# A change to a kernel

A Trainium2 kernel in raw Bass for eight cores. Each change is traced through the code before it is run; then its result is given, and at the end why.

## The inputs

From the reference program:

~~~python
kernel_name = 'mk_seq_preln_d1_jaxref_2048_8f7751'
def setup_inputs(seed: int = 0):
    np.random.seed(seed)
    _w = jnp.asarray
    def _L0_attn_setup():
        import jax, jax.numpy as jnp
        import numpy as np
        D_MODEL = 2048
        N_HEADS = 16
        HEAD_DIM = D_MODEL // N_HEADS
        LN_EPS = 1e-06
        NEG_INF = float('-inf')
        def _layernorm_scale_only(x, scale):
            mean = jnp.mean(x, axis=-1, keepdims=True)
            var = jnp.var(x, axis=-1, keepdims=True)
            return (x - mean) * jax.lax.rsqrt(var + LN_EPS) * scale
        key = jax.random.key(seed)
        ks = jax.random.split(key, 4)
        B, S = (2, 2048)
        x = jax.random.normal(ks[0], (B, S, D_MODEL), dtype=jnp.float32)
        Wqkv = jax.random.normal(ks[1], (D_MODEL, 3 * D_MODEL), dtype=jnp.float32) * 0.02
        q_ln_scale = jnp.ones((D_MODEL,), dtype=jnp.float32)
        k_ln_scale = jnp.ones((D_MODEL,), dtype=jnp.float32)
        out_W = jax.random.normal(ks[2], (D_MODEL, D_MODEL), dtype=jnp.float32) * 0.02
        return {'x': x, 'Wqkv': Wqkv, 'q_ln_scale': q_ln_scale, 'k_ln_scale': k_ln_scale, 'out_W': out_W}
    _L0_attn_in = _L0_attn_setup()
    def _L0_ffn_setup():
        import jax, jax.numpy as jnp
        import numpy as np
        DIM = 2048
        HID = 5632
        ZERO_POINT = 128.0
        def _qlinear(x, wq, scale):
            W = (wq.astype(jnp.float32) - ZERO_POINT) * scale[:, None]
            return jnp.einsum('bsd,hd->bsh', x, W)
        key = jax.random.key(seed)
        ks = jax.random.split(key, 7)
        B, S = (4, 2048)
        sg = jax.random.uniform(ks[1], (HID,)) * (0.02 / np.sqrt(DIM)) + 0.0001
        su = jax.random.uniform(ks[3], (HID,)) * (0.02 / np.sqrt(DIM)) + 0.0001
        sd = jax.random.uniform(ks[5], (DIM,)) * (0.02 / np.sqrt(HID)) + 0.0001
        return {'x': jax.random.normal(ks[0], (B, S, DIM), dtype=jnp.float32), 'wq_gate': jax.random.randint(ks[2], (HID, DIM), 0, 256, dtype=jnp.int32), 's_gate': sg, 'wq_up': jax.random.randint(ks[4], (HID, DIM), 0, 256, dtype=jnp.int32), 's_up': su, 'wq_down': jax.random.randint(ks[6], (DIM, HID), 0, 256, dtype=jnp.int32), 's_down': sd}
    _L0_ffn_in = _L0_ffn_setup()
    _d = {
        "L0_attn_x": _L0_attn_in["x"],
        "L0_attn_Wqkv": _L0_attn_in["Wqkv"],
        "L0_attn_q_ln_scale": _L0_attn_in["q_ln_scale"],
        "L0_attn_k_ln_scale": _L0_attn_in["k_ln_scale"],
        "L0_attn_out_W": _L0_attn_in["out_W"],
        "L0_ffn_wq_gate": _L0_ffn_in["wq_gate"],
        "L0_ffn_s_gate": _L0_ffn_in["s_gate"],
        "L0_ffn_wq_up": _L0_ffn_in["wq_up"],
        "L0_ffn_s_up": _L0_ffn_in["s_up"],
        "L0_ffn_wq_down": _L0_ffn_in["wq_down"],
        "L0_ffn_s_down": _L0_ffn_in["s_down"],
    }
    _x0 = _d["L0_attn_x"]
    _d["L0_attn_x"] = jax.random.normal(jax.random.fold_in(jax.random.key(seed), 1), (16, 2048, 2048), dtype=_x0.dtype)
    del _x0
    return _d
~~~

## The kernel

This version passes the check below. Parts that the changes do not touch are left out, as marked.

~~~python
import numpy as np
from contextlib import ExitStack
import concourse.bass as bass
import concourse.mybir as mybir
from concourse.bass_utils import run_bass_kernel_spmd
F32 = mybir.dt.float32
BF16 = mybir.dt.bfloat16
I32 = mybir.dt.int32
I8 = mybir.dt.int8
AF = mybir.ActivationFunctionType
ALU = mybir.AluOpType
AX = mybir.AxisListType
NCORES = 8
B, S, D = 16, 2048, 2048
BL = B // NCORES
T = BL * S
NT = T // 128
HID = 5632
NHC = HID // 128
NH = 16
E3 = 3 * D
EPS1 = 1e-5
# ... lines 23 to 29 stand in the diff
        self.ap = ap
    def at(self, off_b, shape, dtype):
        n = DT_SIZE[dtype]
        for x in shape[1:]:
            n *= x
        assert off_b % 64 == 0 and off_b + n <= ARENA_B, (off_b, n)
        v = self.ap[:, off_b:off_b + n].bitcast(dtype)
        if len(shape) == 2:
            return v
        if len(shape) == 3:
            return v.rearrange("p (a b) -> p a b", a=shape[1])
        raise ValueError(shape)
class Chain:
    def __init__(self, e, sem):
        self.e, self.sem, self.n, self.seen = e, sem, 0, 0
    def done(self, ins):
        self.n += 1
        ins.then_inc(self.sem, 1)
        return self.n
# ... lines 49 to 53 left out
STEPS = []
# ... lines 55 to 65 left out
GSTEP = 128
LAG = 5
NSLOT = GSTEP + LAG + 2
def interleave(grp):
    slots = NSLOT if grp < 3 else 0
    t = 0
    for j in range(4 * NHC):
        while t < slots and t * 150 < 2 * 150 + j * NSLOT:
# ... lines 74 to 79 stand in the diff
    nc = bass.Bass("TRN2", target_bir_lowering=False)
    X = nc.dram_tensor("k_x", [BL, S, D], F32, kind="ExternalInput").ap()
    WQKV = nc.dram_tensor("k_wqkv", [D, E3], F32, kind="ExternalInput").ap()
    QG = nc.dram_tensor("k_qg", [128, 16], F32, kind="ExternalInput").ap()
    KG = nc.dram_tensor("k_kg", [128, 16], F32, kind="ExternalInput").ap()
    WO = nc.dram_tensor("k_wo", [D, D], F32, kind="ExternalInput").ap()
    WG = nc.dram_tensor("k_wg", [NHC, 128, D], I32, kind="ExternalInput").ap()
    SG = nc.dram_tensor("k_sg", [128, NHC], F32, kind="ExternalInput").ap()
    WU = nc.dram_tensor("k_wu", [NHC, 128, D], I32, kind="ExternalInput").ap()
# ... lines 89 to 93 left out
    scr_qT = nc.dram_tensor("k_scr_qt", [BL, 16, 128, S], BF16, kind="Internal").ap()
    scr_kT = nc.dram_tensor("k_scr_kt", [BL, 16, 128, S], BF16, kind="Internal").ap()
    scr_v = nc.dram_tensor("k_scr_v", [BL, NH, 128, 16, 128], BF16, kind="Internal").ap()
    scr_cT = nc.dram_tensor("k_scr_ct", [BL, 16, 128, S], BF16, kind="Internal").ap()
    scr_xp = nc.dram_tensor("k_scr_xp", [T, D], F32, kind="Internal").ap()
    scr_wo = nc.dram_tensor("k_scr_wo", [128, 16, D], BF16, kind="Internal").ap()
    scr_wg = nc.dram_tensor("k_scr_wg", [NHC, 128, D], BF16, kind="Internal").ap()
    scr_wu = nc.dram_tensor("k_scr_wu", [NHC, 128, D], BF16, kind="Internal").ap()
    scr_tT = nc.dram_tensor("k_scr_tt", [NHC, 128, T], BF16, kind="Internal").ap()
    with ExitStack() as ctx:
        ident_bf = ctx.enter_context(nc.sbuf_tensor("k_identb", [128, 128], BF16))
        cmask = ctx.enter_context(nc.sbuf_tensor("k_cmask", [128, 128], BF16))
        vecs = ctx.enter_context(nc.sbuf_tensor("k_vecs", [128, 240], F32))
        smalls = ctx.enter_context(nc.sbuf_tensor("k_smalls", [128, 64], F32))
        stats = ctx.enter_context(nc.sbuf_tensor("k_stats", [128, 128], F32))
        arena_t = ctx.enter_context(nc.sbuf_tensor("k_arena", [128, ARENA_B], I8))
        psA_t = ctx.enter_context(nc.psum_tensor("k_psA", [128, 2048], F32))
        psB_t = ctx.enter_context(nc.psum_tensor("k_psB", [128, 2048], F32))
        A = Arena(arena_t[:, :])
        psA = psA_t[:, :]
        psB = psB_t[:, :]
        psAB = [psA, psB]
        qg_sb = vecs[:, 0:16]
        kg_sb = vecs[:, 16:32]
        g_sb = vecs[:, 32:48]
# ... lines 119 to 122 left out
        pmax = [smalls[:, 16 + i:17 + i] for i in range(4)]
        negmax = [smalls[:, 20 + i:21 + i] for i in range(4)]
# ... lines 125 to 128 left out
        one = smalls[:, 38:39]
        xst = [stats[:, 0:24], stats[:, 24:48]]
        qst = [stats[:, 48:72], stats[:, 72:96]]
        xmv = [stats[:, 96:98], stats[:, 98:100]]
# ... lines 133 to 135 left out
        xrs = [stats[:, 108:109], stats[:, 109:110]]
        qrs = [stats[:, 110:111], stats[:, 111:112]]
        qnm = [stats[:, 112:113], stats[:, 113:114]]
        def sem(name):
            return ctx.enter_context(nc.semaphore("s_" + name))
        s_dve = sem("dve")
        s_const, s_vld, s_vcp = sem("const"), sem("vld"), sem("vcp")
        s_xld, s_ht, s_hst = ([sem(n + "%d" % i) for i in range(3)] for n in ("xld", "ht", "hst"))
# ... lines 144 to 151 stand in the diff
        s_qg, s_sc, s_neg, s_ex, s_rz, s_pn, s_cx, s_cev = (
            sem(n) for n in ("qg", "sc", "neg", "ex", "rz", "pn", "cx", "cev"))
        s_wo32, s_wo, s_wost = sem("wo32"), sem("wo"), sem("wost")
        s_cld, s_x2ld, s_xpst, s_h2t = (
            [sem(n + "0"), sem(n + "1")] for n in ("cld", "x2ld", "xpst", "h2t"))
        s_omm, s_xp, s_ovar, s_osq, s_oh = (sem(n) for n in ("omm", "xp", "ovar", "osq", "oh"))
# ... lines 158 to 163 stand in the diff
        s_ddq, s_dmm, s_dev = sem("ddq"), sem("dmm"), sem("dev")
        wr_sb = [A.at(68 * KB, [128, 16, 2048], BF16), A.at(4 * KB, [128, 16, 2048], BF16)]
        hT_t = [A.at(o * KB, [128, 16, 128], BF16) for o in (132, 136, 140)]
        xa = [A.at(o * KB, [128, D], F32) for o in (144, 152, 160)]
        h_bf = [A.at(168 * KB, [128, D], BF16), A.at(172 * KB, [128, D], BF16)]
        tp_ps = [t.bitcast(BF16).rearrange("p (c t) -> p c t", c=16)
                 for t in (psB[:, 0:1024], psB[:, 1024:2048], psA[:, 0:1024])]
        q_bf = [A.at(176 * KB, [128, D], BF16), A.at(180 * KB, [128, D], BF16)]
# ... lines 172 to 196 stand in the diff
        tT_t = [A.at(106 * KB, [128, NHC, 512], BF16), A.at(0, [128, NHC, 512], BF16)]
        xp_t = [A.at(194 * KB, [128, 512], F32), A.at(196 * KB, [128, 512], F32)]
        y_t = [A.at(198 * KB, [128, 512], F32), A.at(200 * KB, [128, 512], F32)]
# ... lines 200 to 226 stand in the diff
            e.wait_ge(s_cst[0], 256 * (grp + 1))
            e.wait_ge(s_cst[1], 256 * (grp + 1))
        def wait_proj_done(e, grp):
            e.wait_ge(s_omm, 32 * (grp + 1))
# ... lines 231 to 253 left out
        def sync_program(e):
# ... lines 255 to 268 left out
            def qk_transpose(n):
                e.wait_ge(s_qn, n + 1)
                if n >= 2:
                    e.wait_ge(s_qst[n % 2], 16 * (n // 2))
                e.dma_start_transpose(out=qkT_stage[n % 2], in_=q_bf[n % 2]).then_inc(s_qt[n % 2], 16)
            for i in range(3):
                x_load(i)
# ... lines 276 to 310 stand in the diff
                    e.wait_ge(s_xpst[i % 2], 16 * (i // 2))
                e.dma_start(out=xpa[i // 8][i % 2], in_=X[s, t0:t0 + 128, :]).then_inc(s_x2ld[i % 2], 16)
            def h2_transpose(i):
# ... lines 314 to 323 stand in the diff
                proj_loads(8 * grp + 1)
                if grp:
                    e.wait_ge(s_wost, 16)
                    for p in range(4):
                        e.wait_ge(s_gu, 88 * grp - 12 + 3 * p)
# ... lines 329 to 335 stand in the diff
                    if i % 8 < 6:
                        proj_loads(i + 2)
# ... lines 338 to 365 left out
        def gpsimd_program(e):
# ... lines 367 to 400 left out
            def dequantise(u):
                e.wait_ge(s_ild[u % 2], 16 * (u // 2 + 1))
                if u >= 2:
                    e.wait_ge(s_ist[u % 2], 16 * (u // 2))
                e.tensor_scalar(out=gu_bf[u % 2], in0=gu_i32[u % 2], scalar1=-128.0, scalar2=one,
# ... lines 406 to 430 stand in the diff
                e.wait_ge(s_ex, PIECES_TO[k])
# ... lines 432 to 438 stand in the diff
                    q_gamma(NH * grp)
                if t % 8 == 6 and t < GSTEP - 8:
# ... lines 441 to 446 stand in the diff
                e.wait_ge(s_mu, 2 * n + 2)
# ... lines 448 to 459 stand in the diff
                    e.wait_ge(s_xp, 4 * i + 4)
                    e.dma_start(out=scr_xp[s * S + t0:s * S + t0 + 128, :], in_=xpa[grp][i % 2]
                                ).then_inc(s_xpst[i % 2], 16)
                for kind, j in interleave(grp):
                    if kind == "slot":
                        slot(grp + 1, j)
                        continue
# ... lines 467 to 472 stand in the diff
                e.wait_ge(s_dev, m + 1)
                e.dma_start(out=Y[i // 16, (i % 16) * 128:(i % 16 + 1) * 128, q * 512:(q + 1) * 512],
                            in_=y_t[m % 2]).then_inc(s_y[m % 2], 16)
        def tensor_program(e):
            e.wait_ge(s_const, 2)
            def qkv_tile(n, d):
# ... lines 479 to 485 left out
                for es in range(4):
                    ins = e.matmul(psAB[n % 2][:, es * 512:(es + 1) * 512], hT_t[n % 3][:, d, :],
# ... lines 488 to 490 left out
            for i in range(3):
                e.wait_ge(s_xh, i + 1)
                for d in range(16):
                    ins = e.transpose(tp_ps[i][:, d, :], h_bf[i % 2][:, d * 128:(d + 1) * 128], ident_bf[:, :])
                ins.then_inc(s_tp, 1)
            e.wait_ge(s_h0, 3)
# ... lines 497 to 525 stand in the diff
                ins.then_inc(s_sc, 1)
            def context(hi):
                s, qt, h, sub, k_len, p0 = STEPS[4 * hi + 3]
                hd = hi // 2
                for i in range(4):
                    e.wait_ge(s_pt[i], 16 * (hi + 1))
                e.wait_ge(s_vvld[h % 3], 16 * head_uses(hd))
                if hi >= 2:
                    e.wait_ge(s_cev, hi - 1)
# ... lines 535 to 542 stand in the diff
                if t < GSTEP:
                    scores(k, 0)
                if t >= LAG + 3 and (t - LAG) % 4 == 3 and t - LAG < GSTEP:
                    context((k - LAG) // 4)
                if t < GSTEP and STEPS[k][4] > 1024:
                    scores(k, 1)
            def proj(i, es):
                grp, w = i // 8, 4 * i + es
                if es == 0:
# ... lines 552 to 559 stand in the diff
                        e.wait_ge(s_mu, 88 * grp)
# ... lines 561 to 567 stand in the diff
                c, hf, up = j // 4, j % 4 // 2, j % 2
                n = NHC * grp + c
                if c == 0 and not up:
                    e.wait_ge(s_h2t[0], 16 * (4 * grp + 2 * hf + 2))
# ... lines 572 to 588 stand in the diff
                        proj(i, es)
                for kind, j in interleave(grp):
                    if kind == "slot":
# ... lines 592 to 609 left out
        def vector_program(e):
# ... lines 611 to 661 left out
            def row_max(k, pn):
                s, qt, h, sub, k_len, p0 = STEPS[k]
# ... lines 664 to 674 stand in the diff
                if k >= 4:
                    e.wait_ge(s_ex, PIECES_TO[k - 4])
                e.tensor_tensor(out=negmax[k % 4], in0=pmax[(k % 2) * 2], in1=pmax[(k % 2) * 2 + 1], op=ALU.min
                                ).then_inc(s_neg, 1)
            def row_sum(k):
                s, qt, h, sub, k_len, p0 = STEPS[k]
# ... lines 681 to 687 left out
            def slot(grp, t):
                k = GSTEP * grp + t
                if t < GSTEP:
                    at = row_max(k, 0)
                    if STEPS[k][4] > 1024:
                        join_max(k, row_max(k, 1))
                if 1 <= t <= GSTEP:
                    row_sum(k - 1)
            def proj_norm(i):
# ... lines 697 to 707 left out
                e.bn_aggr(out=xmv[b], in_=xst[b]).then_inc(s_ovar, 1)
                e.wait_ge(s_osq, i + 1)
# ... lines 710 to 716 stand in the diff
                n = NHC * grp + c
                if not up:
                    e.wait_ge(s_th, 2 * n + hf + 1)
                    e.scalar_tensor_tensor(out=sig_sb[hf], in0=sig_sb[hf], scalar=1.0, in1=gm_ps[0],
                                           op0=ALU.add, op1=ALU.mult).then_inc(s_ga, 1)
# ... lines 722 to 764 left out
        def scalar_program(e):
            e.wait_ge(s_const, 2)
            def x_root(i):
                e.wait_ge(s_xvar, i + 1)
# ... lines 769 to 780 stand in the diff
                e.dma_start(out=gu_i32[u % 2], in_=(WU if u % 2 else WG)[u // 2]).then_inc(s_ild[u % 2], 16)
            def h_copy(i):
                e.wait_ge(s_tp, i + 1)
                e.activation(out=hT_t[i], in_=tp_ps[i], func=AF.Identity).then_inc(s_h0, 1)
# ... lines 785 to 790 left out
            for n in range(2 * NT):
# ... lines 792 to 797 left out
                q_room(n)
                e.activation(out=q_bf[n % 2], in_=psAB[n % 2], func=AF.Identity, bias=qnm[n % 2], scale=qrs[n % 2]
# ... lines 800 to 836 stand in the diff
                e.wait_ge(s_neg, k + 1)
# ... lines 838 to 844 stand in the diff
                n, at = divmod(t - LAG, 4)
                if n >= 1 and at == 0:
                    context_evacuate(32 * grp + n - 1)
                if n >= 1 and at == 1:
                    context_store(32 * grp + n - 1)
                    if n % 2 == 0 and n // 2 + 2 < NH:
                        head_loads(NH * grp + n // 2 + 2)
                if grp and t == 3:
                    head_loads(NH * grp + 1)
                if grp and t == 5:
                    head_loads(NH * grp + 2)
                if t < GSTEP:
                    exponentials(GSTEP * grp + t)
# ... lines 858 to 889 stand in the diff
                    e.wait_ge(s_ovar, i + 1)
# ... lines 891 to 907 stand in the diff
                        continue
# ... lines 909 to 918 stand in the diff
        block.tensor(tensor_program)
        block.vector(vector_program)
# ... lines 921 to 958 left out
~~~

## The check

Each version is built for the chip and then run in the instruction-level simulator with its race detector on. The run must end, and the outputs must be finite and agree with the reference within bounds. A version can fail by a data race, a semaphore race, a deadlock, NaN or inf, wrong values, a read of memory that it has not written, or a refusal by the build. The simulator fills memory that was never written with NaN and refuses most reads of bytes that still belong to an earlier tile.

## Change 1, to the kernel above

~~~diff
--- before.py
+++ after.py
@@ -23,7 +23,7 @@
 EPS2 = 1e-6
 ISQ = float(1.0 / np.sqrt(128.0))
 KB = 1024
-ARENA_B = 204 * KB
+ARENA_B = 205 * KB
 DT_SIZE = {F32: 4, BF16: 2, I32: 4, I8: 1}
 class Arena:
     def __init__(self, ap):
@@ -74,6 +74,16 @@
             yield "slot", t
             t += 1
         yield "chunk", j
+V0 = 40
+def v_order():
+    t = 0
+    for c in range(4 * NT):
+        while t < NSLOT and t * 84 < (c - V0) * NSLOT:
+            yield "slot", t
+            t += 1
+        yield "chunk", c
+KU, VU = 28, 28
+SPLIT = (KU + VU) // 2
 def pieces_of(k_len):
     return [(k0, min(1024, k_len - k0)) for k0 in range(0, k_len, 1024)]
 def build_nc():
@@ -144,8 +154,10 @@
         s_xvar, s_xsq, s_xh = sem("xvar"), sem("xsq"), sem("xh")
         s_tp, s_h0 = sem("tp"), sem("h0")
         s_w = [[sem("w%s%d" % (n, i)) for i in range(4)] for n in ("q", "k", "v")]
-        s_qt, s_qst, s_vst = ([sem(n + "0"), sem(n + "1")] for n in ("qt", "qst", "vst"))
+        s_qt, s_qst = ([sem(n + "0"), sem(n + "1")] for n in ("qt", "qst"))
         s_mm, s_qvar, s_qsq, s_qr, s_qn = (sem(n) for n in ("mm", "qvar", "qsq", "qr", "qn"))
+        s_vst = [sem("vst%d" % i) for i in range(4)]
+        s_vmm, s_vev = sem("vmm"), sem("vev")
         s_qkld, s_vvld = ([sem(n + "%d" % i) for i in range(3)] for n in ("qkld", "vvld"))
         s_pt = [sem("pt%d" % i) for i in range(4)]
         s_cst = [sem("cst0"), sem("cst1")]
@@ -158,6 +170,8 @@
         s_ild, s_ist, s_gbl, s_ubl, s_tst = (
             [sem(n + "0"), sem(n + "1")] for n in ("ild", "ist", "gbl", "ubl", "tst"))
         s_idq, s_g, s_gu, s_th, s_ga, s_mu = (sem(n) for n in ("idq", "g", "gu", "th", "ga", "mu"))
+        s_gld, s_uld, s_gst, s_ust = ([sem(n + "0"), sem(n + "1")] for n in ("gld", "uld", "gst", "ust"))
+        s_gdq, s_udq = sem("gdq"), sem("udq")
         s_sdb = sem("sdb")
         s_tld = [[sem("tld%d%d" % (b, p)) for p in range(4)] for b in range(2)]
         s_dld, s_xpld, s_y = ([sem(n + "0"), sem(n + "1")] for n in ("dld", "xpld", "y"))
@@ -172,25 +186,38 @@
         qkT_stage = [A.at(184 * KB, [128, 16, 128], BF16), A.at(188 * KB, [128, 16, 128], BF16)]
         gu_i32 = [A.at(144 * KB, [128, 2048], I32), A.at(152 * KB, [128, 2048], I32)]
         gu_bf = [A.at(160 * KB, [128, 2048], BF16), A.at(164 * KB, [128, 2048], BF16)]
-        h2T_sb = A.at(0, [128, 16, 1024], BF16)
-        kT_h = [A.at(o * KB, [128, S], BF16) for o in (32, 36, 40)]
-        vT_h = [A.at(o * KB, [128, 16, 128], BF16) for o in (44, 48, 52)]
-        qT_h = [A.at(o * KB, [128, 1024], BF16) for o in (56, 58, 60)]
-        p_bf = [A.at(o * KB, [128, S], BF16) for o in (62, 66, 70)]
-        psc_bf = [A.at(o * KB, [128, S], BF16) for o in (74, 78, 82, 86)]
-        pT_sb = [A.at(o * KB, [128, 16, 512], BF16) for o in (90, 106)]
-        cT_h = [A.at(122 * KB, [128, 512], BF16), A.at(123 * KB, [128, 512], BF16)]
-        sc_ps = [psA[:, 0:1024], psA[:, 1024:2048], psB[:, 1024:2048]]
+        half_i32 = [A.at(144 * KB, [128, 1024], I32), A.at(148 * KB, [128, 1024], I32)]
+        half_bf = [A.at(152 * KB, [128, 1024], BF16), A.at(154 * KB, [128, 1024], BF16)]
+        v_stage = [A.at(o * KB, [128, 512], BF16) for o in (176, 177, 178, 179)]
+        h2T_sb = [A.at((68 if g == 0 else 0) * KB, [128, 16, 1024], BF16) for g in range(4)]
+        at_k = [(172, 174, 180), (132, 134, 136), (32, 36, 40), (32, 36, 40)]
+        at_v = [(182, 184, 186), (138, 140, 142), (44, 48, 52), (44, 48, 52)]
+        at_q = [(188, 190, 192), (144, 146, 148), (56, 58, 60), (56, 58, 60)]
+        at_p = [(194, 196, 198), (150, 152, 154), (62, 66, 70), (62, 66, 70)]
+        at_s = [(200, 202, 0, 2), (156, 158, 160, 162), (74, 78, 82, 86), (74, 78, 82, 86)]
+        at_t = [(156, 164), (100, 108), (90, 106), (90, 106)]
+        at_c = [(204, 204), (116, 117), (122, 123), (122, 123)]
+        kmax = [1024, 1024, 2048, 2048]
+        kT_h = [[A.at(o * KB, [128, kmax[g]], BF16) for o in at_k[g]] for g in range(4)]
+        vT_h = [[A.at(o * KB, [128, kmax[g] // 128, 128], BF16) for o in at_v[g]] for g in range(4)]
+        qT_h = [[A.at(o * KB, [128, 1024], BF16) for o in at_q[g]] for g in range(4)]
+        p_bf = [[A.at(o * KB, [128, kmax[g]], BF16) for o in at_p[g]] for g in range(4)]
+        psc_bf = [[A.at(o * KB, [128, kmax[g]], BF16) for o in at_s[g]] for g in range(4)]
+        pT_sb = [[A.at(o * KB, [128, kmax[g] // 128, 512], BF16) for o in at_t[g]] for g in range(4)]
+        cT_h = [[A.at(o * KB, [128, 512], BF16) for o in at_c[g]] for g in range(4)]
+        sc_ps = [psA[:, 0:1024], psA[:, 1024:2048]]
         ctx_ps = [psB[:, 0:512], psB[:, 512:1024]]
         gm_ps = [psB[:, 1024:1536], psB[:, 1536:2048]]
-        wo_sb = [A.at((126 if g == 0 else 62) * KB, [128, 16, D], BF16) for g in range(4)]
-        xpa = [[A.at((o + (90 if g == 0 else 126)) * KB, [128, D], F32) for o in (0, 8)] for g in range(4)]
-        cT_t = [A.at(36 * KB, [128, 16, 128], BF16), A.at(40 * KB, [128, 16, 128], BF16)]
-        h2_bf = [A.at(48 * KB, [128, D], BF16), A.at(52 * KB, [128, D], BF16)]
-        wg_bf = [A.at(190 * KB, [128, 2048], BF16), A.at(174 * KB, [128, 2048], BF16)]
-        wu_bf = [A.at(194 * KB, [128, 2048], BF16), A.at(178 * KB, [128, 2048], BF16)]
-        sig_sb = [A.at(182 * KB, [128, 512], F32), A.at(184 * KB, [128, 512], F32)]
-        tT_sb = [A.at(198 * KB, [128, 1024], BF16), A.at(200 * KB, [128, 1024], BF16)]
+        wo_sb = [A.at(o * KB, [128, 16, D], BF16) for o in (4, 100, 62, 62)]
+        xpa = [[A.at((o + b) * KB, [128, D], F32) for b in (0, 8)] for o in (164, 164, 126, 126)]
+        cT_t = [[A.at((o + b) * KB, [128, 16, 128], BF16) for b in (0, 4)] for o in (116, 36, 36, 36)]
+        h2_bf = [[A.at((o + b) * KB, [128, D], BF16) for b in (0, 4)] for o in (124, 48, 48, 48)]
+        wg_i32 = [A.at(0, [128, 2048], I32), A.at(8 * KB, [128, 2048], I32)]
+        wu_i32 = [A.at(16 * KB, [128, 2048], I32), A.at(24 * KB, [128, 2048], I32)]
+        wg_bf = [A.at(180 * KB, [128, 2048], BF16), A.at(184 * KB, [128, 2048], BF16)]
+        wu_bf = [A.at(188 * KB, [128, 2048], BF16), A.at(192 * KB, [128, 2048], BF16)]
+        sig_sb = [A.at(196 * KB, [128, 512], F32), A.at(198 * KB, [128, 512], F32)]
+        tT_sb = [A.at(200 * KB, [128, 1024], BF16), A.at(202 * KB, [128, 1024], BF16)]
         sd_b = A.at(44 * KB, [128, D], F32)
         wd_i32 = [A.at(52 * KB, [128, 2, 512], I32), A.at(56 * KB, [128, 2, 512], I32)]
         wd_bf = [A.at(62 * KB, [128, NHC, 512], BF16), A.at(150 * KB, [128, NHC, 512], BF16)]
@@ -200,27 +227,25 @@
         def tokens(i):
             s, g = GROUPS[i // 8]
             return s, g * 1024 + i % 8 * 128
-        def score_buffer(p):
-            return p % 3 if p < GSTEP else (p - GSTEP) % 2
+        def v_bank(c):
+            return psA[:, c * 512:(c + 1) * 512] if c < 4 else gm_ps[c % 2]
         def head_uses(hd):
             grp, h = divmod(hd, NH)
             return grp * (6 if h % 3 == 0 else 5) + h // 3 + 1
-        def dequant_turns(n):
-            def upto(m):
-                return max(0, 4 * (m - 8) // 3) if m <= NT else 32 + 7 * (m - NT) // 4
-            return range(upto(n - NT), upto(n - NT + 1)) if n >= NT else range(0)
+        def dequant_turns(m):
+            def upto(x):
+                return max(0, (x - 8) * KU // (NT - 8))
+            return range(upto(m), upto(m + 1))
+        def gate_loads(n):
+            return n // 2 + 1 - (0 if n < NHC else (NHC - SPLIT) // 2)
         def h_wait(e, n):
             if n < 3:
                 e.wait_ge(s_h0, n + 1)
             else:
                 e.wait_ge(s_ht[n % 3], 16 * (n // 3))
-        def wait_qkv_done(e):
-            e.wait_ge(s_mm, 3 * NT)
-            e.wait_ge(s_qn, 3 * NT)
-            e.wait_ge(s_qst[0], 16 * NT)
-            e.wait_ge(s_qst[1], 16 * NT)
-            e.wait_ge(s_vst[0], 16 * (NT // 2))
-            e.wait_ge(s_vst[1], 16 * (NT // 2))
+        def wait_k_done(e):
+            e.wait_ge(s_mm, 2 * NT)
+            e.wait_ge(s_qn, 2 * NT)
         def wait_attention_done(e, grp):
             e.wait_ge(s_cx, 32 * (grp + 1))
             e.wait_ge(s_pn, GSTEP * (grp + 1))
@@ -276,35 +301,37 @@
             x_load(3)
             def h_load(n):
                 i = n % NT
-                e.wait_ge(s_mm, n - 2)
+                if n - 3 < 2 * NT:
+                    e.wait_ge(s_mm, n - 2)
+                else:
+                    e.wait_ge(s_vmm, 4 * (n - 2 - 2 * NT))
                 e.wait_ge(s_hst[i % 3], 16 * (i // 3 + 1))
                 if n < NT + 3:
                     e.wait_ge(s_hst[n % 3], 16 * ((n - 3) // 3 + 1))
                 e.dma_start(out=hT_t[n % 3], in_=scr_hT[i].rearrange("p (c t) -> p c t", c=16)
                             ).then_inc(s_ht[n % 3], 16)
-            for n in range(3 * NT - 2):
+            for n in range(2 * NT):
                 if n + 4 < NT:
                     x_load(n + 4)
                 if 3 <= n + 2 < NT:
                     h_transpose(n + 2)
                 elif n:
                     h_load(n + 2)
-                if n < 2 * NT:
-                    qk_transpose(n)
-            wait_qkv_done(e)
+                qk_transpose(n)
             def p_transpose(k):
                 s, qt, h, sub, k_len, p0 = STEPS[k]
                 hi = k // 4
                 e.wait_ge(s_pn, k + 1)
                 if hi >= 2 and sub == 0:
                     e.wait_ge(s_cx, hi - 1)
-                e.dma_start_transpose(out=pT_sb[hi % 2][:, 0:k_len // 128, sub * 128:(sub + 1) * 128],
-                                      in_=psc_bf[k % 4][:, 0:k_len]).then_inc(s_pt[k % 4], 16)
+                grp = k // GSTEP
+                e.dma_start_transpose(out=pT_sb[grp][hi % 2][:, 0:k_len // 128, sub * 128:(sub + 1) * 128],
+                                      in_=psc_bf[grp][k % 4][:, 0:k_len]).then_inc(s_pt[k % 4], 16)
             def proj_loads(i):
                 s, t0 = tokens(i)
                 if i >= 2:
                     e.wait_ge(s_omm, 4 * (i - 1))
-                e.dma_start(out=cT_t[i % 2], in_=scr_cT[s, :, :, t0:t0 + 128].rearrange("c p t -> p c t")
+                e.dma_start(out=cT_t[i // 8][i % 2], in_=scr_cT[s, :, :, t0:t0 + 128].rearrange("c p t -> p c t")
                             ).then_inc(s_cld[i % 2], 16)
                 if i >= 2:
                     e.wait_ge(s_oh, i - 1)
@@ -314,10 +341,15 @@
                 e.wait_ge(s_oh, i + 1)
                 if i % 8 == 0:
                     e.wait_ge(s_gu, 88 * (i // 8))
-                e.dma_start_transpose(out=h2T_sb[:, :, i % 8 * 128:(i % 8 + 1) * 128], in_=h2_bf[i % 2]
+                e.dma_start_transpose(out=h2T_sb[i // 8][:, :, i % 8 * 128:(i % 8 + 1) * 128], in_=h2_bf[i // 8][i % 2]
                                       ).then_inc(s_h2t[i % 2], 16)
-            for k in range(GSTEP):
-                p_transpose(k)
+            for kind, j in v_order():
+                if kind == "slot":
+                    if j < GSTEP:
+                        p_transpose(j)
+                elif j % 4 == 0 and j // 4 + 2 < NT:
+                    h_load(2 * NT + j // 4 + 2)
+            e.wait_ge(s_vmm, 4 * NT)
             for grp in range(4):
                 wait_attention_done(e, grp)
                 proj_loads(8 * grp)
@@ -329,7 +361,7 @@
                         e.dma_start(out=wo_sb[grp][:, 4 * p:4 * p + 4, :], in_=scr_wo[:, 4 * p:4 * p + 4, :]
                                     ).then_inc(s_wo, 16)
                 if grp == 0:
-                    e.wait_ge(s_wo32, 16)
+                    e.wait_ge(s_wo32, 64)
                     e.dma_start(out=scr_wo, in_=wo_sb[0]).then_inc(s_wost, 16)
                 for i in range(8 * grp, 8 * grp + 8):
                     h2_transpose(i)
@@ -406,25 +438,35 @@
                                 op0=ALU.add, op1=ALU.mult).then_inc(s_idq, 1)
                 e.wait_ge(s_idq, u + 1)
                 e.dma_start(out=(scr_wu if u % 2 else scr_wg)[u // 2], in_=gu_bf[u % 2]).then_inc(s_ist[u % 2], 16)
+            def half_dequantise(v):
+                u, x = KU + v // 2, v % 2
+                e.wait_ge(s_ild[x], 16 * (KU // 2 + v // 2 + 1))
+                e.wait_ge(s_ist[0], 16 * (KU // 2 + (v // 2 if x == 0 else 0)))
+                e.wait_ge(s_ist[1], 16 * (KU // 2 + (v // 2 if x else 0)))
+                e.tensor_scalar(out=half_bf[x], in0=half_i32[x], scalar1=-128.0, scalar2=one,
+                                op0=ALU.add, op1=ALU.mult).then_inc(s_idq, 1)
+                e.wait_ge(s_idq, KU + v + 1)
+                e.dma_start(out=(scr_wu if u % 2 else scr_wg)[u // 2, :, x * 1024:(x + 1) * 1024], in_=half_bf[x]
+                            ).then_inc(s_ist[x], 16)
+            def v_store(c):
+                i, es = divmod(c, 4)
+                s, blk = divmod(i, 16)
+                e.wait_ge(s_vev, c + 1)
+                e.dma_start(out=scr_v[s, 4 * es:4 * es + 4, :, blk, :].rearrange("h t d -> t h d"),
+                            in_=v_stage[c % 4].rearrange("p (h d) -> p h d", h=4)).then_inc(s_vst[c % 4], 16)
             for n in range(NT, 2 * NT):
                 qk_store(n)
                 if n % 3 == 0 and n // 3 < 19:
                     qkv_weights(2, 0, n // 3 - 11)
-                for u in dequant_turns(n - 1):
+                for u in dequant_turns(n - NT - 1):
                     dequantise(u)
-            for i in range(NT):
-                s, blk = divmod(i, 16)
-                for u in dequant_turns(2 * NT + i - 1):
-                    dequantise(u)
-                e.wait_ge(s_qn, 2 * NT + i + 1)
-                e.dma_start(out=scr_v[s, :, :, blk, :].rearrange("h t d -> t h d"),
-                            in_=q_bf[i % 2].rearrange("p (h d) -> p h d", h=NH)).then_inc(s_vst[i % 2], 16)
-            for u in dequant_turns(3 * NT - 1):
+            for u in dequant_turns(NT - 1):
                 dequantise(u)
             def q_gamma(hd):
                 h = hd % 16
+                grp = hd // NH
                 e.wait_ge(s_qkld[h % 3], 32 * head_uses(hd))
-                e.tensor_scalar(out=qT_h[h % 3], in0=qT_h[h % 3], scalar1=1.0, scalar2=g_sb[:, h:h + 1],
+                e.tensor_scalar(out=qT_h[grp][h % 3], in0=qT_h[grp][h % 3], scalar1=1.0, scalar2=g_sb[:, h:h + 1],
                                 op0=ALU.mult, op1=ALU.mult).then_inc(s_qg, 1)
             def p_scale(k):
                 k_len = STEPS[k][4]
@@ -432,7 +474,8 @@
                 e.wait_ge(s_rz, k + 1)
                 if k >= 4:
                     e.wait_ge(s_pt[k % 4], 16 * (k // 4))
-                e.tensor_scalar(out=psc_bf[k % 4][:, 0:k_len], in0=p_bf[k % 3][:, 0:k_len], scalar1=1.0,
+                grp = k // GSTEP
+                e.tensor_scalar(out=psc_bf[grp][k % 4][:, 0:k_len], in0=p_bf[grp][k % 3][:, 0:k_len], scalar1=1.0,
                                 scalar2=rz[k % 4], op0=ALU.mult, op1=ALU.mult).then_inc(s_pn, 1)
             def slot(grp, t):
                 if t == 0:
@@ -441,6 +484,28 @@
                     q_gamma(NH * grp + t // 8 + 1)
                 if 1 <= t <= GSTEP:
                     p_scale(GSTEP * grp + t - 1)
+            def gate_dequantise(n):
+                m = n - SPLIT
+                e.wait_ge(s_gld[n % 2], 16 * (m // 2 + 1))
+                e.wait_ge(s_g, 2 * n - 2)
+                if m >= 2:
+                    e.wait_ge(s_gst[n % 2], 16 * (m // 2))
+                e.tensor_scalar(out=wg_bf[n % 2], in0=wg_i32[n % 2], scalar1=-128.0, scalar2=one,
+                                op0=ALU.add, op1=ALU.mult).then_inc(s_gdq, 1)
+            def up_dequantise(n):
+                m = n - SPLIT
+                e.wait_ge(s_uld[n % 2], 16 * (m // 2 + 1))
+                e.wait_ge(s_gu, 2 * n - 2)
+                if m >= 2:
+                    e.wait_ge(s_ust[n % 2], 16 * (m // 2))
+                e.tensor_scalar(out=wu_bf[n % 2], in0=wu_i32[n % 2], scalar1=-128.0, scalar2=one,
+                                op0=ALU.add, op1=ALU.mult).then_inc(s_udq, 1)
+            def gate_store(n):
+                e.wait_ge(s_gdq, n - SPLIT + 1)
+                e.dma_start(out=scr_wg[n], in_=wg_bf[n % 2]).then_inc(s_gst[n % 2], 16)
+            def up_store(n):
+                e.wait_ge(s_udq, n - SPLIT + 1)
+                e.dma_start(out=scr_wu[n], in_=wu_bf[n % 2]).then_inc(s_ust[n % 2], 16)
             def t_store(n):
                 grp, c = divmod(n, NHC)
                 s, t0 = tokens(8 * grp)
@@ -448,12 +513,20 @@
                 e.dma_start(out=scr_tT[c, :, s * S + t0:s * S + t0 + 1024], in_=tT_sb[n % 2]
                             ).then_inc(s_tst[n % 2], 16)
             e.wait_ge(s_vcp, 1)
-            wait_qkv_done(e)
-            e.wait_ge(s_ist[0], 16 * NHC)
-            e.wait_ge(s_ist[1], 16 * NHC)
-            e.dma_start(out=wo_sb[0], in_=WO.rearrange("(c p) e -> p c e", p=128)).then_inc(s_wo32, 16)
-            for t in range(NSLOT):
-                slot(0, t)
+            wait_k_done(e)
+            for kind, j in v_order():
+                if kind == "slot":
+                    slot(0, j)
+                    continue
+                if j:
+                    v_store(j - 1)
+                if j % 16 == 8 and j < 64:
+                    e.dma_start(out=wo_sb[0][:, j // 4 - 2:j // 4 + 2, :],
+                                in_=WO[(j // 4 - 2) * 128:(j // 4 + 2) * 128, :].rearrange("(c p) e -> p c e", p=128)
+                                ).then_inc(s_wo32, 16)
+                if j % 2 == 0 and 1 <= j // 2 <= 2 * VU:
+                    half_dequantise(j // 2 - 1)
+            v_store(4 * NT - 1)
             for grp in range(4):
                 for i in range(8 * grp, 8 * grp + 8):
                     s, t0 = tokens(i)
@@ -467,6 +540,13 @@
                     n = NHC * grp + j // 4
                     if j % 4 == 1 and j > 4:
                         t_store(n - 1)
+                    if grp == 0 and j % 4 == 2 and SPLIT <= n + 2 < NHC:
+                        gate_dequantise(n + 2)
+                    if grp == 0 and j % 4 == 3 and SPLIT <= n + 2 < NHC:
+                        gate_store(n + 2)
+                        up_dequantise(n + 2)
+                    if grp == 0 and j % 4 == 0 and SPLIT <= n + 1 < NHC:
+                        up_store(n + 1)
                 t_store(NHC * grp + NHC - 1)
             for m in range(128):
                 q, i = divmod(m, NT)
@@ -497,29 +577,42 @@
             for d in range(16):
                 qkv_tile(0, d)
                 qkv_tile(1, d)
-            for n in range(2, 3 * NT):
+            for n in range(2, 2 * NT):
                 for d in range(16):
                     qkv_tile(n, d)
-            wait_qkv_done(e)
+            def v_chunk(c):
+                i, es = divmod(c, 4)
+                n = 2 * NT + i
+                if es == 0:
+                    h_wait(e, n)
+                if c < 6:
+                    e.wait_ge(s_qn, 2 * NT - (1 if c < 4 else 0))
+                else:
+                    e.wait_ge(s_vev, c - 1)
+                for d in range(16):
+                    if c == 0 and d % 4 == 0:
+                        e.wait_ge(s_w[2][d // 4], 32)
+                    ins = e.matmul(v_bank(c), hT_t[n % 3][:, d, :], wr_sb[0][:, d, es * 512:(es + 1) * 512],
+                                   start=(d == 0), stop=(d == 15))
+                ins.then_inc(s_vmm, 1)
             def scores(k, pn):
                 s, qt, h, sub, k_len, p0 = STEPS[k]
                 hd = k // 8
                 pcs = pieces_of(k_len)
                 k0, kw = pcs[pn]
                 p = p0 + pn
-                b = score_buffer(p)
+                b = p % 2
                 if k % 8 == 0 and pn == 0:
                     e.wait_ge(s_qkld[h % 3], 32 * head_uses(hd))
                     e.wait_ge(s_qg, hd + 1)
-                if p >= GSTEP:
+                if p >= 2:
                     e.wait_ge(s_ex, p - 1)
-                elif p >= 3:
-                    e.wait_ge(s_ex, p - 2)
+                grp = k // GSTEP
                 q0 = (k % 8) * 128
                 for ks in range(0, kw, 512):
                     w = min(512, kw - ks)
-                    ins = e.matmul(sc_ps[b][:, ks:ks + w], qT_h[h % 3][:, q0:q0 + 128],
-                                   kT_h[h % 3][:, k0 + ks:k0 + ks + w], start=True,
+                    ins = e.matmul(sc_ps[b][:, ks:ks + w], qT_h[grp][h % 3][:, q0:q0 + 128],
+                                   kT_h[grp][h % 3][:, k0 + ks:k0 + ks + w], start=True,
                                    stop=(k0 + ks + w < k_len))
                 if pn == len(pcs) - 1:
                     ins = e.matmul(sc_ps[b][:, kw - 128:kw], ident_bf[:, :], cmask[:, :], start=False, stop=True)
@@ -535,8 +628,8 @@
                 nkc = (qt + 1) * 4
                 for kc in range(nkc):
                     jlo = max(0, kc - qt * 4)
-                    ins = e.matmul(ctx_ps[hi % 2][:, jlo * 128:512], vT_h[h % 3][:, kc, :],
-                                   pT_sb[hi % 2][:, kc, jlo * 128:512], start=(kc == 0), stop=(kc == nkc - 1))
+                    ins = e.matmul(ctx_ps[hi % 2][:, jlo * 128:512], vT_h[hi // 32][h % 3][:, kc, :],
+                                   pT_sb[hi // 32][hi % 2][:, kc, jlo * 128:512], start=(kc == 0), stop=(kc == nkc - 1))
                 ins.then_inc(s_cx, 1)
             def slot(grp, t):
                 k = GSTEP * grp + t
@@ -552,8 +645,8 @@
                     e.wait_ge(s_cld[i % 2], 16 * (i // 2 + 1))
                 if w % 32 == 0:
                     if grp == 0:
-                        e.wait_ge(s_wo32, 16)
-                        e.wait_ge(s_ex, GSTEP)
+                        e.wait_ge(s_wo32, 64)
+                        e.wait_ge(s_vev, 4 * NT)
                     else:
                         e.wait_ge(s_wo, 64 * grp)
                         e.wait_ge(s_ga, 88 * grp)
@@ -561,7 +654,7 @@
                 elif w % 32 >= 2:
                     e.wait_ge(s_xp, w - 1)
                 for d in range(16):
-                    ins = e.matmul(gm_ps[es % 2], cT_t[i % 2][:, d, :], wo_sb[grp][:, d, es * 512:(es + 1) * 512],
+                    ins = e.matmul(gm_ps[es % 2], cT_t[grp][i % 2][:, d, :], wo_sb[grp][:, d, es * 512:(es + 1) * 512],
                                    start=(d == 0), stop=(d == 15))
                 ins.then_inc(s_omm, 1)
             def gate_up(grp, j):
@@ -572,17 +665,22 @@
                     e.wait_ge(s_h2t[1], 16 * (4 * grp + 2 * hf + 2))
                 if c == 0 and hf == 0:
                     e.wait_ge(s_xp, 32 * (grp + 1))
-                if hf == 0:
-                    e.wait_ge((s_ubl if up else s_gbl)[n % 2], 16 * (n // 2 + 1))
+                if hf == 0 and SPLIT <= n < NHC:
+                    e.wait_ge(s_udq if up else s_gdq, n - SPLIT + 1)
+                elif hf == 0:
+                    e.wait_ge((s_ubl if up else s_gbl)[n % 2], 16 * gate_loads(n))
                 if 2 * n + hf:
                     e.wait_ge(s_mu if up else s_ga, 2 * n + hf)
                 w = (wu_bf if up else wg_bf)[n % 2]
                 for d in range(16):
-                    ins = e.matmul(gm_ps[up], w[:, d * 128:(d + 1) * 128], h2T_sb[:, d, hf * 512:(hf + 1) * 512],
+                    ins = e.matmul(gm_ps[up], w[:, d * 128:(d + 1) * 128], h2T_sb[grp][:, d, hf * 512:(hf + 1) * 512],
                                    start=(d == 0), stop=(d == 15))
                 ins.then_inc(s_gu if up else s_g, 1)
-            for t in range(NSLOT):
-                slot(0, t)
+            for kind, j in v_order():
+                if kind == "slot":
+                    slot(0, j)
+                else:
+                    v_chunk(j)
             for grp in range(4):
                 for i in range(8 * grp, 8 * grp + 8):
                     for es in range(4):
@@ -664,11 +762,11 @@
                 k0, kw = pieces_of(k_len)[pn]
                 e.wait_ge(s_sc, p0 + pn + 1)
                 if k_len > 1024:
-                    return own.done(e.reduce_max(pmax[(k % 2) * 2 + pn], sc_ps[score_buffer(p0 + pn)][:, 0:kw],
+                    return own.done(e.reduce_max(pmax[(k % 2) * 2 + pn], sc_ps[(p0 + pn) % 2][:, 0:kw],
                                                  axis=AX.X, negate=True))
                 if k >= 4:
                     e.wait_ge(s_ex, PIECES_TO[k - 4])
-                e.reduce_max(negmax[k % 4], sc_ps[score_buffer(p0 + pn)][:, 0:kw], axis=AX.X, negate=True
+                e.reduce_max(negmax[k % 4], sc_ps[(p0 + pn) % 2][:, 0:kw], axis=AX.X, negate=True
                              ).then_inc(s_neg, 1)
             def join_max(k, at):
                 own.after(at)
@@ -710,7 +808,7 @@
                 own.after(own.done(e.reciprocal(xrs[b], xsd[b])))
                 if i >= 2:
                     e.wait_ge(s_h2t[b], 16 * (i // 2))
-                e.tensor_scalar(out=h2_bf[b], in0=xpa[grp][b], scalar1=xmv[b][:, 0:1], scalar2=xrs[b],
+                e.tensor_scalar(out=h2_bf[grp][b], in0=xpa[grp][b], scalar1=xmv[b][:, 0:1], scalar2=xrs[b],
                                 op0=ALU.subtract, op1=ALU.mult).then_inc(s_oh, 1)
             def gate_up(grp, j):
                 c, hf, up = j // 4, j % 4 // 2, j % 2
@@ -769,12 +867,8 @@
                 e.activation(out=xsd[i % 2], in_=xmv[i % 2][:, 1:2], func=AF.Sqrt, bias=eps1, scale=1.0
                              ).then_inc(s_xsq, 1)
             def q_room(n):
-                if n < 2:
-                    return
-                if n - 2 < 2 * NT:
-                    e.wait_ge(s_qt[n % 2], 16 * ((n - 2) // 2 + 1))
-                else:
-                    e.wait_ge(s_vst[n % 2], 16 * ((n - 2 - 2 * NT) // 2 + 1))
+                if n >= 2:
+                    e.wait_ge(s_qt[n % 2], 16 * (n // 2))
             def gate_up_load(u):
                 if u >= 2:
                     e.wait_ge(s_idq, u - 1)
@@ -800,37 +894,38 @@
                              ).then_inc(s_qn, 1)
                 if n == NT:
                     e.wait_ge(s_xh, NT)
-                for u in dequant_turns(n):
+                for u in dequant_turns(n - NT):
                     gate_up_load(u)
             def head_loads(hd):
                 grp, h = divmod(hd, NH)
                 s, g = GROUPS[grp]
                 b = h % 3
-                kmax = (g + 1) * 1024
                 if h >= 3:
                     e.wait_ge(s_cx, 2 * (hd - 2))
                 elif grp:
                     e.wait_ge(s_cx, 32 * grp)
-                    if h:
+                    if h and grp > 1:
                         e.wait_ge(s_omm, 32 * grp)
                         e.wait_ge(s_h2t[0], 64 * grp)
                         e.wait_ge(s_h2t[1], 64 * grp)
                 if hd == NH:
-                    e.wait_ge(s_vst[0], 16 * (NT // 2))
-                    e.wait_ge(s_vst[1], 16 * (NT // 2))
-                e.dma_start(out=qT_h[b], in_=scr_qT[s, h, :, g * 1024:(g + 1) * 1024]).then_inc(s_qkld[b], 16)
-                e.dma_start(out=kT_h[b][:, 0:kmax], in_=scr_kT[s, h, :, 0:kmax]).then_inc(s_qkld[b], 16)
-                e.dma_start(out=vT_h[b][:, 0:kmax // 128, :], in_=scr_v[s, h, :, 0:kmax // 128, :]
+                    for x in range(4):
+                        e.wait_ge(s_vst[x], 16 * NT)
+                e.dma_start(out=qT_h[grp][b], in_=scr_qT[s, h, :, g * 1024:(g + 1) * 1024]).then_inc(s_qkld[b], 16)
+                e.dma_start(out=kT_h[grp][b], in_=scr_kT[s, h, :, 0:kmax[grp]]).then_inc(s_qkld[b], 16)
+                e.dma_start(out=vT_h[grp][b], in_=scr_v[s, h, :, 0:kmax[grp] // 128, :]
                             ).then_inc(s_vvld[b], 16)
             def context_evacuate(hi):
                 e.wait_ge(s_cx, hi + 1)
                 if hi >= 2:
                     e.wait_ge(s_cst[hi % 2], 16 * (hi // 2))
-                e.activation(out=cT_h[hi % 2], in_=ctx_ps[hi % 2], func=AF.Identity).then_inc(s_cev, 1)
+                if 1 <= hi < 32:
+                    e.wait_ge(s_cst[(hi - 1) % 2], 16 * ((hi + 1) // 2))
+                e.activation(out=cT_h[hi // 32][hi % 2], in_=ctx_ps[hi % 2], func=AF.Identity).then_inc(s_cev, 1)
             def context_store(hi):
                 s, qt, h = STEPS[4 * hi][0:3]
                 e.wait_ge(s_cev, hi + 1)
-                e.dma_start(out=scr_cT[s, h, :, qt * 512:(qt + 1) * 512], in_=cT_h[hi % 2]
+                e.dma_start(out=scr_cT[s, h, :, qt * 512:(qt + 1) * 512], in_=cT_h[hi // 32][hi % 2]
                             ).then_inc(s_cst[hi % 2], 16)
             def exponentials(k):
                 s, qt, h, sub, k_len, p0 = STEPS[k]
@@ -838,7 +933,7 @@
                 if k >= 3:
                     e.wait_ge(s_pn, k - 2)
                 for pn, (k0, kw) in enumerate(pieces_of(k_len)):
-                    e.activation(out=p_bf[k % 3][:, k0:k0 + kw], in_=sc_ps[score_buffer(p0 + pn)][:, 0:kw],
+                    e.activation(out=p_bf[k // GSTEP][k % 3][:, k0:k0 + kw], in_=sc_ps[(p0 + pn) % 2][:, 0:kw],
                                  func=AF.Exp, bias=negmax[k % 4], scale=1.0,
                                  accum_out=zacc[(k % 4) * 2 + pn]).then_inc(s_ex, 1)
             def slot(grp, t):
@@ -858,32 +953,62 @@
             def gate_weights(n):
                 if n >= 2:
                     e.wait_ge(s_g, 2 * n - 2)
+                if n >= NHC:
+                    e.wait_ge(s_gst[n % 2], 8 * (NHC - SPLIT))
                 e.dma_start(out=wg_bf[n % 2], in_=scr_wg[n % NHC]).then_inc(s_gbl[n % 2], 16)
             def up_weights(n):
                 if n >= 2:
                     e.wait_ge(s_gu, 2 * n - 2)
+                if n >= NHC:
+                    e.wait_ge(s_ust[n % 2], 8 * (NHC - SPLIT))
                 e.dma_start(out=wu_bf[n % 2], in_=scr_wu[n % NHC]).then_inc(s_ubl[n % 2], 16)
+            def gate_integers(n):
+                if n == SPLIT:
+                    e.wait_ge(s_wost, 16)
+                if n >= SPLIT + 2:
+                    e.wait_ge(s_gdq, n - SPLIT - 1)
+                e.dma_start(out=wg_i32[n % 2], in_=WG[n]).then_inc(s_gld[n % 2], 16)
+            def up_integers(n):
+                if n >= SPLIT + 2:
+                    e.wait_ge(s_udq, n - SPLIT - 1)
+                e.dma_start(out=wu_i32[n % 2], in_=WU[n]).then_inc(s_uld[n % 2], 16)
             def gate_tanh(n, hf):
                 c = n % NHC
                 e.wait_ge(s_g, 2 * n + hf + 1)
                 if n:
                     e.wait_ge(s_mu, 2 * (n - 1) + hf + 1)
                 e.activation(out=sig_sb[hf], in_=gm_ps[0], func=AF.Tanh, scale=sgh_sb[:, c:c + 1]).then_inc(s_th, 1)
-            for n in range(2 * NT, 3 * NT):
-                e.wait_ge(s_mm, n + 1)
-                q_room(n)
-                e.activation(out=q_bf[n % 2], in_=psAB[n % 2], func=AF.Identity).then_inc(s_qn, 1)
-                for u in dequant_turns(n):
-                    gate_up_load(u)
-                if n == 2 * NT + 24:
+            def half_load(v):
+                u, x = KU + v // 2, v % 2
+                if v >= 2:
+                    e.wait_ge(s_idq, KU + v - 1)
+                else:
+                    e.wait_ge(s_idq, KU)
+                e.dma_start(out=half_i32[x], in_=(WU if u % 2 else WG)[u // 2, :, x * 1024:(x + 1) * 1024]
+                            ).then_inc(s_ild[x], 16)
+            def v_evacuate(c):
+                e.wait_ge(s_vmm, c + 1)
+                if c == 0:
+                    e.wait_ge(s_qt[0], 16 * NT)
+                if c >= 4:
+                    e.wait_ge(s_vst[c % 4], 16 * (c // 4))
+                e.activation(out=v_stage[c % 4], in_=v_bank(c), func=AF.Identity).then_inc(s_vev, 1)
+            for kind, j in v_order():
+                if kind == "slot":
+                    slot(0, j)
+                    continue
+                v_evacuate(j)
+                if j % 2 == 0 and j // 2 < 2 * VU:
+                    half_load(j // 2)
+                if j == V0 - 4:
                     e.wait_ge(s_qst[0], 16 * NT)
                     e.wait_ge(s_qst[1], 16 * NT)
-                    e.wait_ge(s_vst[0], 16 * 8)
-                    e.wait_ge(s_vst[1], 16 * 8)
+                    e.wait_ge(s_qt[0], 16 * NT)
+                    e.wait_ge(s_qt[1], 16 * NT)
+                    for x in range(4):
+                        e.wait_ge(s_vst[x], 16 * 8)
                     for hd in range(3):
                         head_loads(hd)
-            for t in range(NSLOT):
-                slot(0, t)
             e.wait_ge(s_vcp, 2)
             for grp in range(4):
                 for i in range(8 * grp, 8 * grp + 8):
@@ -891,17 +1016,16 @@
                     e.activation(out=xsd[i % 2], in_=xmv[i % 2][:, 1:2], func=AF.Sqrt, bias=eps1, scale=1.0
                                  ).then_inc(s_osq, 1)
                     if i == 0:
-                        e.wait_ge(s_ist[0], 16 * NHC)
-                        e.wait_ge(s_ist[1], 16 * NHC)
-                        gate_weights(0)
-                        up_weights(0)
+                        wait_attention_done(e, 0)
+                        e.wait_ge(s_ist[0], 16 * (KU // 2 + VU))
+                        e.wait_ge(s_ist[1], 16 * (KU // 2 + VU))
+                        for n in range(2):
+                            gate_weights(n)
+                            up_weights(n)
                     if i % 8 == 2 and grp < 3:
                         head_loads(NH * (grp + 1))
-                if grp == 0:
-                    e.wait_ge(s_omm, 32)
-                    e.wait_ge(s_wost, 16)
-                    gate_weights(1)
-                up_weights(NHC * grp + 1)
+                if grp:
+                    up_weights(NHC * grp + 1)
                 for kind, j in interleave(grp):
                     if kind == "slot":
                         slot(grp + 1, j)
@@ -909,10 +1033,14 @@
                     n = NHC * grp + j // 4
                     if j % 2 == 0:
                         gate_tanh(n, j % 4 // 2)
-                    if j % 4 == 0 and j and n + 1 < 4 * NHC:
+                    if j % 4 == 0 and j and (n + 1 < SPLIT or NHC <= n + 1 < 4 * NHC):
                         up_weights(n + 1)
-                    if j % 4 == 2 and n + 2 < 4 * NHC:
+                    if j % 4 == 2 and (n + 2 < SPLIT or NHC <= n + 2 < 4 * NHC):
                         gate_weights(n + 2)
+                    if j % 4 == 0 and SPLIT <= n + 3 < NHC:
+                        gate_integers(n + 3)
+                    if j % 4 == 2 and SPLIT <= n + 3 < NHC:
+                        up_integers(n + 3)
         block = ctx.enter_context(nc.Block())
         block.sync(sync_program)
         block.gpsimd(gpsimd_program)
~~~

### Trace

1. The diff in order.
- ARENA_B becomes 205 KB.
- `v_order`, KU, VU and SPLIT are new: 128 V chunks are interleaved with group 0's 135 slots.
- New semaphores: s_vst[4], s_vmm, s_vev, s_gld, s_uld, s_gst, s_ust, s_gdq, s_udq.
- Arena map: half_i32, half_bf, v_stage, per-group attention buffers, wo_sb, xpa, cT_t, h2_bf, h2T_sb, wg_i32, wu_i32; sc_ps shrinks to two.
- Helpers: v_bank, dequant_turns, gate_loads, wait_k_done.
- sync: h_load, the p_transpose loop, the s_vmm wait, the wo32 count.
- gpsimd: half_dequantise, v_store, gate/up dequantise and store, WO in four pieces.
- tensor: v_chunk, score waits, proj and gate_up waits.
- vector: score buffer index, h2_bf index.
- scalar: q_room, head_loads, context_evacuate, integer loads, half_load, v_evacuate, final loops.

2. Space. The highest new buffer is `at_c[0]` at 204 KB, [128,512] BF16 = 1024 bytes, ending at 205*1024 = 209920 = ARENA_B, so the assert holds. Besides the arena, each partition holds 256 + 256 (ident, mask) + 960 (vecs) + 256 (smalls) + 512 (stats) = 2240 bytes. The sum is 212160 bytes, against the about 208 KiB the Trainium skill's SBUF page calls usable on trn2. It fits by about 700 bytes on the tensors printed.

3. `v_order` by hand. Slot t comes before chunk c when t*84 < (c-40)*135. Chunk 40 gives none; chunk 41 gives t=0,1. Slot 134 needs c-40 > 83.4, so it precedes chunk 124. Chunks 124 to 127 follow every slot, on every engine that walks this order.

4. PSUM at the start of V. Do chunks 0-3 in psA meet unread K tiles? They wait `s_qn` 63, covering tile 62, the last in psA; chunks 4 and 5, in gm_ps, wait 64. From chunk 6 the wait is s_vev ≥ c-1, so chunk c-2 has left its bank. The first scores come after chunk 40, when s_vev ≥ 39 has been waited, so psA is free. ctx_ps in psB was read out by s_qn 64. These banks are ordered.

5. Could V deadlock? `v_evacuate(c)` waits store c-4, and gpsimd issues `v_store(j - 1)` at chunk j. h_load at j=4i waits s_vmm ≥ j. The earlier loop loads n up to 2*NT+1, so tiles 64 and 65 exist. At j=36 scalar waits 128 on each s_vst, meaning stores 0-31, which gpsimd finishes issuing at j=32; this needs half_dequantise up to v=14, whose loads scalar issued by j=30. No cycle appears.

6. Half pieces. KU=28 gives 14 increments of 16 per s_ild and s_ist. v=0 waits s_ild[0] ≥ 240; v=55 waits s_ild[1] ≥ 16*(14+27+1) = 672, the 42nd. half_i32 over gu_i32 is guarded by s_idq 28, half_bf by both s_ist waits. pT_sb[0] (156-172) over gu_bf follows s_pn from gpsimd, which had already waited those s_ist values. Rows n < 28 are complete, and SPLIT = 28 continues them.

7. WO. Pieces go out at j = 8, 24, 40, 56 for rows 0, 4, 8, 12, so 64 is the full sum. Target 4-68 KB held wr_sb[1], covered by wait_k_done.

8. cT_h[0] has both entries at 204. hi=1 waits s_cst[0] ≥ 16 and hi=2 waits s_cst[1] ≥ 16, each the preceding store. Ordered.

9. gate_loads: n=26 gives 14 loads; n=44 gives 23-8 = 15, the next increment. Group 0's wg_i32/wu_i32 (0-32 KB) give way to h2T_sb[1] after s_gu ≥ 88. Both hold.

10. v_stage, at 176, 177, 178, 179 KB, [128,512] BF16. Its first writer waits `s_qt[0]`, so q_bf[0] has been read. Who comes next at these bytes? `xpa` for group 0 has o=164, b in (0, 8): xpa[0][0] is 164-172 and xpa[0][1] is [128, D] F32, 8 KB, 172-180. That range contains all four v_stage buffers as well as kT 172-176.

11. Which waits precede the xpa[0][1] DMA on sync? After the v_order loop: `e.wait_ge(s_vmm, 4 * NT)`, then `wait_attention_done(e, 0)`, which is s_cx 32, s_pn 128, s_cst[0] 256 and s_cst[1] 256, then proj_loads(0) and proj_loads(1). In proj_loads the s_omm, s_oh and s_xpst waits are all for i >= 2, so i=1 waits for nothing more.

12. Do those values cover v_stage? s_vmm 128 means the last V matmul has finished. Only then can scalar run `v_evacuate(127)`, which waits `s_vmm, c + 1` = 128 and writes 179 KB, and then gpsimd run v_store(127), which waits s_vev 128 and reads it. So s_vmm is met before these accesses begin.

13. Does attention close it indirectly? The last context_store is at slot 134 (n=32, at=1), before chunk 124 on scalar, so s_cst may be complete before chunks 124-127 are evacuated. s_pn 128 comes from slot 128 and s_cx 32 from slot 132 or earlier ((t-5)%4 == 3, t-5 = 127), both sooner. Group 0 reads only V blocks of the first 1024 keys. None of the four stands behind s_vev 128 or any final s_vst.

14. The s_vst full wait is in head_loads(16) on scalar, and `s_vev, 4 * NT` is waited by tensor in proj; neither is on sync before that DMA. The cT_t load ahead of it on the same queue does not help: the DMA page of the Trainium skill orders DMAs only by completion semaphores. Thus sync's write of X into 172-180 KB is unordered with scalar's write of v_stage[3] and the DMA reads of the last v_stage buffers. The suspicion stands.

15. Remaining places. Group 1's buffers 132-164 over hT_t, half and pT_sb[0] follow scalar's s_ist, s_cx and s_vst waits. pT_sb[1] at 100-116 over wr_sb[0] follows s_vmm 128 on sync. cT_h[1] over cT_t[0] is behind s_cx 33, after proj on the same PE order. No other failure surfaces.

16. Forecast: the missing order is in the program on every schedule, since s_vmm 128 releases sync and scalar together. A race detector should flag xpa[0][1] against v_stage at the turn from V to projection, before any value comparison.

Verdict before the run: it fails with a data race (chance of passing: 5 in 100).

### Result

The version failed with a data race.

~~~text
RaceCondition: Single-core race (core 0)
WRITE(k_arena) without proper synchronization with prior op READ(k_arena) that updates s_vst0 to 512, but this WRITE only waited on s_vst0 >= 496. Both are SDMA packets (numbered per (queue, engine) ring, over the whole run, in the order their producers registered them): prior is packets on SWDGE queue 0 (qPoolDynamic) engines 0,1,2,3,4,5,6,7,8,9,10,11,12,13,14,15 (#332 on engine 0); current is packets on HWDGE queue of SP (qSPDynamicHW) engines 0,1,2,3,4,5,6,7,8,9,10,11,12,13,14,15 (#324 on engine 0): different DMA queues, and nothing but a waited semaphore orders packets across queues. Remed [cut]
Prior Instruction I-4148 :  PL DMACopy out=[dt.bfloat16@k_scr_v_set+4196224:[[2048, 128], [262144, 4], [1, 128]]] in=[dt.bfloat16@k_arena_set+90112:[[104960, 128], [128, 4], [1, 128]]] queue=qPoolDynamic mode=Copy oob_is_err=True cce_op=AluOpType.bypass single_packet=False ant_dge_precooked=False  update:S[s_vst0]+=16
Current Instruction I-906 :  SP DMACopy out=[dt.float32@k_arena_set+44032:[[52480, 128], [1, 2048]]] in=[dt.float32@k_x_set+262144:[[2048, 128], [1, 2048]]] queue=qSPDynamicHW mode=Copy oob_is_err=True cce_op=AluOpType.bypass single_packet=False ant_dge_precooked=True  update:S[s_x2ld1]+=16
~~~

## Trying a fix

Steps 10 to 14 found this fault. The pending READ is `v_store(124)`, from `v_stage[0]` at 176 KB; the WRITE fills `xpa[0][1]`, 172 to 180 KB. `s_vmm` 128 carries `s_vst0` only to 496, through `v_evacuate(124)`. Sync needs 512 on all four; the message is cut at its remedy.

~~~diff
--- before.py
+++ after.py
@@ -351,4 +351,6 @@
                     h_load(2 * NT + j // 4 + 2)
             e.wait_ge(s_vmm, 4 * NT)
+            for x in range(4):
+                e.wait_ge(s_vst[x], 16 * NT)
             for grp in range(4):
                 wait_attention_done(e, grp)
~~~

The 128 stores give each of four semaphores 32 increments of 16, exactly 512, so all stage reads, and the evacuations before them, precede the load of `xpa[0][1]`. Sync has issued every transpose of group 0 and every V load by then, and the last stores need nothing later from it, so no cycle is formed. No buffer moves. The remaining risk is a second overlap in the new map, above all with the left-out down-projection waits. Chance of passing: 85 in 100.

The patched version passed the check.

The passing run confirms that the race is gone and shows no second fault in the simulator; the patched version was not run on a chip. The patch cures the fault and keeps the whole change. It gives up a little overlap: the `cT_t` loads and `xpa[0][0]`, which do not lie over `v_stage`, now also wait for the last V stores.

## Why change 1 failed

The deciding rule, from the message and the Trainium skill's DMA page, is that only a waited completion semaphore orders DMAs on different queues. The V store is on gpsimd's queue and the load of `xpa[0][1]` is on sync's. The end of the last V matmul says nothing of the stores that follow it.

Before the change, `wait_qkv_done(e)` made sync wait for every V store, on both `s_vst` semaphores, before attention began. The change removed that wait so that V could run beside attention, and placed `v_stage` under `xpa[0][1]`.

A chip could therefore store X bytes as V; the missing order is real there too.

The trace in hindsight. The forecast was right. Steps 10 to 14 decided it: the overlap of `xpa[0][1]` with `v_stage`, and the finding that neither `s_vmm` 128 nor the attention counts stand behind the last V stores.

Step 14 named scalar's write of `v_stage[3]` as well as the DMA reads; the message names a read of `v_stage[0]`, and the four-way wait covers both. Step 11's list of waits in `wait_attention_done` can be read in full from the diff and the printed lines. The patched version, which keeps every other part of change 1, supports the closings in steps 4 to 9 and 15 for the simulator only.

To carry over. When a change lets a staging buffer's producer run alongside a phase whose next buffers overlay it, check that the next writer is ordered, by its own wait or through a chain of waits, after the completion of the last store from every staging slot that it overlays, and not only after the matmul that feeds it.
